# A change to a kernel

A Trainium2 kernel in Tile. Each change is traced through the code before it is run; then its result is given, and at the end why.

## The inputs

From the reference program:

~~~python
kernel_name = 'mk_perceiver_d4_seqx_r4_c9b012'
~~~

The reference program's inputs, by name, type and shape:

~~~text
x: float32 [32, 32, 256]
ctx_768: float32 [32, 257, 192]
L0_xattn_Wq: float32 [256, 256]
L0_xattn_bq: float32 [256]
L0_xattn_Wk: float32 [192, 256]
L0_xattn_bk: float32 [256]
L0_xattn_Wv: float32 [192, 256]
L0_xattn_bv: float32 [256]
L0_xattn_Wo: float32 [256, 256]
L0_xattn_bo: float32 [256]
L0_attn_Wq: float32 [256, 256]
L0_attn_Wk: float32 [256, 256]
L0_attn_Wv: float32 [256, 256]
L0_attn_Wo: float32 [256, 256]
L0_attn_Wqp: float32 [256, 256]
L0_attn_Wkp: float32 [256, 256]
L0_attn_lambda_raw: float32 [16]
L0_ffn_gate_w: float32 [256, 8]
L0_ffn_gate_b: float32 [8]
L0_ffn_w1: float32 [8, 256, 1024]
L0_ffn_b1: float32 [8, 1024]
L0_ffn_w2: float32 [8, 1024, 256]
L0_ffn_b2: float32 [8, 256]
L1_xattn_Wq: float32 [256, 256]
L1_xattn_bq: float32 [256]
L1_xattn_Wk: float32 [192, 256]
L1_xattn_bk: float32 [256]
L1_xattn_Wv: float32 [192, 256]
L1_xattn_bv: float32 [256]
L1_xattn_Wo: float32 [256, 256]
L1_xattn_bo: float32 [256]
L1_attn_w_qkv: float32 [256, 768]
L1_attn_w_out: float32 [256, 256]
L1_attn_b_out: float32 [256]
L1_attn_gamma: float32 [256]
L1_attn_beta: float32 [256]
L1_ffn_gate: float32 [256, 16]
L1_ffn_W1: float32 [16, 256, 512]
L1_ffn_b1: float32 [16, 512]
L1_ffn_W2: float32 [16, 512, 256]
L1_ffn_b2: float32 [16, 256]
L2_xattn_Wq: float32 [256, 512]
L2_xattn_Wk: float32 [192, 512]
L2_xattn_Wv: float32 [192, 512]
L2_xattn_Wo: float32 [512, 256]
L2_xattn_bo: float32 [256]
L2_attn_attention_mask: int32 [4, 512]
L2_attn_ln_attn_g: float32 [256]
L2_attn_ln_attn_b: float32 [256]
L2_attn_Wq: float32 [256, 256]
L2_attn_bq: float32 [256]
L2_attn_Wk: float32 [256, 256]
L2_attn_bk: float32 [256]
L2_attn_Wv: float32 [256, 256]
L2_attn_bv: float32 [256]
L2_attn_ln_conv_g: float32 [256]
L2_attn_ln_conv_b: float32 [256]
L2_attn_conv_w: float32 [256, 64, 4]
L2_attn_conv_b: float32 [256]
L2_attn_ln_boom_g: float32 [256]
L2_attn_ln_boom_b: float32 [256]
L2_attn_Wb: float32 [1024, 256]
L2_attn_bb: float32 [1024]
L2_attn_Wu: float32 [256, 1024]
L2_attn_bu: float32 [256]
L2_ffn_Wr: float32 [256, 8]
L2_ffn_br: float32 [8]
L2_ffn_W1: float32 [8, 256, 256]
L2_ffn_b1: float32 [8, 256]
L2_ffn_W2: float32 [8, 256, 256]
L2_ffn_b2: float32 [8, 256]
L3_xattn_Wq: float32 [256, 256]
L3_xattn_bq: float32 [256]
L3_xattn_Wk: float32 [192, 256]
L3_xattn_bk: float32 [256]
L3_xattn_Wv: float32 [192, 256]
L3_xattn_bv: float32 [256]
L3_attn_Wq: float32 [256, 16, 16]
L3_attn_Wk: float32 [256, 16, 16]
L3_attn_Wv: float32 [256, 16, 16]
L3_attn_Wout: float32 [16, 16, 256]
L3_ffn_qw: float32 [256, 256]
L3_ffn_qb: float32 [256]
L3_ffn_kw: float32 [256, 64]
L3_ffn_kb: float32 [64]
L3_ffn_vw: float32 [256, 64]
L3_ffn_vb: float32 [64]
L3_ffn_ow: float32 [256, 256]
L3_ffn_ob: float32 [256]
L3_ffn_gate_w: float32 [256, 8]
L3_ffn_w1: float32 [8, 256, 512]
L3_ffn_w2: float32 [8, 512, 256]
L3_ffn_norm1_w: float32 [256]
L3_ffn_norm2_w: float32 [256]
~~~

## The kernel

This version passes the check below. Parts that the changes do not touch are left out, as marked.

~~~python
from contextlib import ExitStack
import concourse.bass as bass
import concourse.tile as tile
from concourse import mybir
from concourse.masks import make_identity
from concourse._compat import with_exitstack
F32 = mybir.dt.float32
U32 = mybir.dt.uint32
I32 = mybir.dt.int32
AF = mybir.ActivationFunctionType
ALU = mybir.AluOpType
AX = mybir.AxisListType
# ... lines 13 to 45 left out
class Kernel:
# ... lines 47 to 117 left out
    def setup(self):
# ... lines 119 to 126 left out
        for i in range(NT):
            xi = self.t(self.const, [P, D], f"x{i}")
            nc.sync.dma_start(xi, a["x"][i * P : (i + 1) * P, :])
            self.x.append(xi)
# ... lines 131 to 176 left out
    def part_last(self, g):
        nc = self.nc
        for ctx, last, m in ((self.ctxA, self.lastA, 4), (self.ctxB, self.lastB, 2)):
            v = ctx.rearrange("p (b k) -> p b k", k=LK)[:, g * m : (g + 1) * m, :]
            by = last[:, g * m : (g + 1) * m]
            nc.vector.tensor_copy(by.unsqueeze(2), v[:, :, LK - 1 : LK])
            nc.vector.tensor_tensor(v, v, by.unsqueeze(2).to_broadcast([P, m, LK]), ALU.subtract)
        for odd in range(2):
            r = slice(64 * odd, 64 * odd + 64)
            nc.vector.tensor_copy(
                self.lastZ[r, 4 * g : 4 * g + 4].rearrange("p (i o) -> p o i", o=2)[:, odd], self.lastB[r, 2 * g : 2 * g + 2]
            )
    def made_early(self, L):
        nc, pre = self.nc, f"L{L}_xattn_"
        self.kb, self.vb = (self.t(self.const, [P, 2, B], n, 1) for n in ("kb", "vb"))
        wk, wv = (self.load_wc(self.a[pre + n]) for n in ("Wk", "Wv"))
        def steps(bs, place, queue):
            if bs[0] == 0:
                self.of_last(self.kb, wk, 0, B, pre + "bk")
                yield
            for b0 in bs[::2]:
                pss = [self.mm_ps() for _ in range(2)]
                for f in range(2):
# ... lines 200 to 206 left out
                    if f == 0:
                        yield
                yield
# ... lines 210 to 213 left out
                yield
            if bs[0] == 0:
                self.of_last(self.vb, wv, 0, B, self.value_bias(L))
                yield
# ... lines 218 to 226 left out
            self.mm(ps[:, 0 : b1 - b0], w[:, 1, fs], self.lastZ[:, b0:b1], False, True)
            self.nc.scalar.activation(out[:, f, b0:b1], ps[:, 0 : b1 - b0], AF.Identity, bias=self.col(bias, f))
    def transpose_tile(self, src, dst, c0, gb=None):
        nc = self.nc
        tp = self.tp_ps()
        for c in range(2):
            nc.tensor.transpose(tp[:, c * P : (c + 1) * P], src[:, c * P : (c + 1) * P], self.ident)
        if gb is None:
            self.copy(dst[:, :, c0 : c0 + P], tp[:, 0:256].rearrange("p (c t) -> p c t", c=2))
        else:
            for c in range(2):
                nc.vector.tensor_scalar(
                    dst[:, c, c0 : c0 + P], tp[:, c * P : (c + 1) * P], self.col(gb[0], c), self.col(gb[1], c), ALU.mult, ALU.add
                )
    def norm(self, src, dst=None):
        nc = self.nc
        mv = self.t(self.small, [P, HT, 2], "mv")
        for i in range(HT):
            st = self.t(self.small, [P, 6], "st")
            nc.vector.bn_stats(st, src[i])
            nc.vector.bn_aggr(mv[:, i, :], st)
        rstd = self.rsqrt(mv[:, :, 1], HT, EPS)
        out = []
        for i in range(HT):
            h = dst[i] if dst else self.t(self.act, [P, D], "h", 4)
            nc.vector.tensor_scalar(h, src[i], mv[:, i, 0:1], rstd[:, i : i + 1], ALU.subtract, ALU.mult)
            out.append(h)
        return out
    def norm_half(self, hf, dst=None, gb=None, src=None):
        src = src or self.x
        hT = self.t(self.act, [P, 2, 512], "hT", 3)
        s = slice(hf * HT, (hf + 1) * HT)
        for i, h in enumerate(self.norm(src[s], dst[s] if dst else None)):
            self.transpose_tile(h, hT, i * P, gb)
        return hT
    def norm_T(self, src, dst=None, gb=None):
        return [self.norm_half(hf, dst, gb, src) for hf in range(NH)]
    def project_T(self, dst, hT, w, nc_out, bias=None, func=AF.Identity):
        for f in range(nc_out):
            ps = self.mm_ps()
            for c in range(2):
                self.mm(ps, w[:, c, f * P : (f + 1) * P], hT[:, c, :], c == 0, c == 1)
            if bias is None and func is AF.Identity:
                self.copy(dst[:, f, :], ps)
            elif bias is None:
                self.nc.scalar.activation(dst[:, f, :], ps, func)
            else:
                self.nc.scalar.activation(dst[:, f, :], ps, func, bias=self.col(bias, f))
    def project_out(self, aT, w, n_in):
        ps = self.mm_ps()
        for c in range(n_in):
            self.mm(ps[:, 0:D], aT(c), w[:, c, :], c == 0, c == n_in - 1)
        return ps[:, 0:D]
    def add_row(self, row):
        for i in range(NT):
            self.nc.gpsimd.tensor_tensor(self.x[i], self.x[i], row, ALU.add)
    def softmax_row(self, src, p, g, scale, mx, sm):
        self.nc.scalar.activation(p[:, g, :], src, AF.Exp, bias=mx[:, g : g + 1], scale=scale, accum_out=sm[:, g : g + 1])
    def xattn_heads(self, L, clip=None, ready=False, between=None):
        nc, a, tc = self.nc, self.a, self.tc
        scale = 0.25
        pre = f"L{L}_xattn_"
        wq = self.load_w(a[pre + "Wq"])
        wk, wv = self.load_wc(a[pre + "Wk"]), self.load_wc(a[pre + "Wv"])
        wo = self.load_w(a[pre + "Wo"])
        bo = self.load_row(pre + "bo")
        if L == 0:
            for g in range(2, 8):
                self.load_ctx_group(g, nc.sync)
        with ExitStack() as st:
            outer = st.enter_context(tc.tile_pool(name=f"xo{L}", bufs=2))
            hT = []
            aT = [self.t(outer, [P, 2, 512], "aT", 2) for _ in range(NH)]
            bq = self.t(outer, [P, 2, 2], "bq", 1)
            kb, vb = (self.kb, self.vb) if ready else (self.t(outer, [P, 2, B], n, 1) for n in ("kb", "vb"))
            def queries(pool, hf):
                q = self.t(pool, [P, 2, 16, 2, S], "qx", 2)
                for f in range(2):
                    ps = self.mm_ps()
                    for c in range(2):
# ... lines 307 to 312 stand in the diff
                    hT.append(self.t(self.act, [P, 2, 512], "hT", 3))
                    for i, hi in enumerate(h):
                        tp = self.tp_ps()
                        for c in range(2):
                            nc.tensor.transpose(tp[:, c * P : (c + 1) * P], hi[:, c * P : (c + 1) * P], self.ident)
                        nc.scalar.copy(hT[-1][:, :, i * P : (i + 1) * P], tp[:, 0:256].rearrange("p (c t) -> p c t", c=2))
                turned(self.norm(self.x[half[0]]))
                at = COL_AT[pre + "bq"]
                nc.vector.tensor_tensor(
                    bq, self.cols[:, at].unsqueeze(2).to_broadcast([P, 2, 2]), self.parity.unsqueeze(1).to_broadcast([P, 2, 2]), ALU.mult
                )
                nc.vector.reduce_sum(heads, self.cst("hm16").rearrange("p (r e) -> p r e", e=2), axis=AX.X)
                if between:
                    between()
                if L == 0:
# ... lines 328 to 338 stand in the diff
                    nc.vector.tensor_tensor(
                        v[:, f], v[:, f], vb[:, f, hf * 16 : hf * 16 + 16].unsqueeze(2).to_broadcast([P, 16, S]), ALU.add
                    )
            def project(hf):
# ... lines 343 to 349 stand in the diff
                def last_scores(b0, b1):
                    n = b1 - b0
                    if not ready:
                        self.of_last(kb, wk, b0, b1, pre + "bk")
                    prod = self.t(pool, [P, 2, 8, 2, S], "prod", 1)
                    for f in range(2):
                        nc.gpsimd.tensor_tensor(
                            prod[:, f].rearrange("p b e s -> p b (e s)"),
                            qx[b0 // 16][:, f, b0 % 16 : b0 % 16 + n].rearrange("p b e s -> p b (e s)"),
                            kb[:, f, b0:b1].unsqueeze(2).to_broadcast([P, n, 2 * S]), ALU.mult,
                        )
                    yield
                    ps = self.mm_ps()
                    for b in range(n):
                        for f in range(2):
                            self.mm(ps[64 * f : 64 * f + 64, 4 * b : 4 * b + 4], prod[:, f, b, :, :], heads)
                    nc.scalar.activation(
                        last[:, b0 // 2 : b1 // 2].rearrange("p i r o -> p i o r"),
                        ps[:, 0 : 4 * n].rearrange("p (i o r) -> p i o r", o=2, r=4), AF.Copy, scale=scale,
                    )
                    yield
                def keys(i):
                    if ready:
                        kt = self.t(pool, [P, 2, 2, 256], "kt", 3)
                        for o in range(2):
                            nc.sync.dma_start(kt[:, o], self.kT[2 * i + o].rearrange("p (f k) -> p f k", f=2))
                        return kt.rearrange("p o f k -> p f o k")
                    kt = self.t(pool, [P, 2, 2, 256], "kt", 2)
                    pss = [self.mm_ps() for _ in range(2)]
                    for f in range(2):
                        fs, at = slice(f * P, (f + 1) * P), slice(f * 256, f * 256 + 256)
                        for o, ps in enumerate(pss):
                            k0 = (2 * i + o) * LK
                            self.mm(ps[:, at], wk[:, 0, fs], self.ctxA[:, k0 : k0 + 256], True, False)
                        for o, ps in enumerate(pss):
                            r = slice(64 * o, 64 * o + 64)
                            self.mm(ps[:, at], wk[r, 1, fs], self.ctxB[r, i * LK : i * LK + 256], False, True)
                    for o, ps in enumerate(pss):
                        (nc.scalar.copy if o else nc.vector.tensor_copy)(kt[:, :, o], ps.rearrange("p (f k) -> p f k", f=2))
                    return kt
                def values(i):
                    v = self.t(pool, [P, 2, 2, D], "v", 3)
                    pss = [self.mm_ps() for _ in range(2)]
                    for j in range(2):
                        for o, ps in enumerate(pss):
                            k0 = (2 * i + o) * LK + j * P
                            self.mm(ps[:, j * D : (j + 1) * D], self.ctxA[:, k0 : k0 + P], wv[:, 0, :], True, False)
                        for o, ps in enumerate(pss):
                            r, k0 = slice(64 * o, 64 * o + 64), i * LK + j * P
                            self.mm(ps[:, j * D : (j + 1) * D], self.ctxB[r, k0 : k0 + P], wv[r, 1, :], False, True)
                        if j == 1 and ready:
                            yield v
                        if j == 1:
                            for o, ps in enumerate(pss):
                                nc.scalar.copy(v[:, o], ps.rearrange("p (j d) -> p j d", j=2))
                        yield v
                def scores(i, kt):
                    scs = [self.sc_ps(), self.sc_ps()]
                    for o in range(2):
                        for f in range(2):
                            for r in range(4):
                                rs, b = slice(32 * r, 32 * r + 32), 2 * i + o
                                self.mm(
                                    scs[r // 2][64 * f : 64 * f + 64, r % 2, o * 256 : o * 256 + 256],
                                    qx[b // 16][rs, f, b % 16, :, :], kt[rs, f, o, :],
                                )
                    return scs
                def maxima(i, k, sc):
                    less = self.t(self.small, [P, 2, 2], "less")
                    la, mx = (v[:, i, 2 * k : 2 * k + 2, :] for v in (last, most))
                    nc.vector.reduce_max(mx, sc.rearrange("p r (o k) -> p r o k", o=2), axis=AX.X)
                    nc.vector.scalar_tensor_tensor(mx, mx, scale, la, ALU.mult, ALU.add)
                    nc.vector.tensor_tensor(mx, mx, la, ALU.max)
                    nc.vector.tensor_tensor(less, la, mx, ALU.subtract)
                    return less
                def exponentials(i, k, sc, less):
                    p = self.t(pool, [P, 2, 2, 256], "p", 4)
                    for g in range(2):
                        for o in range(2):
                            nc.scalar.activation(
                                p[:, g, o, :], sc[:, g, o * 256 : o * 256 + 256], AF.Exp, bias=less[:, g, o : o + 1], scale=scale,
                                accum_out=sums[:, i, 2 * k + g, o : o + 1],
                            )
                    nc.scalar.activation(less, less, AF.Exp)
                    return p
                def over_sums(i, k, less, p, engines=(nc.vector, nc.gpsimd)):
                    sm = sums[:, i, 2 * k : 2 * k + 2, :]
                    nc.vector.tensor_tensor(sm, sm, less, ALU.add)
                    r = self.t(self.small, [P, 2, 2], "over")
                    nc.vector.reciprocal(r, sm)
                    for g, eng in enumerate(engines):
                        eng.tensor_tensor(p[:, g], p[:, g], r[:, g].unsqueeze(2).to_broadcast([P, 2, 256]), ALU.mult)
                def turn(o, ps_, copies=(nc.vector.tensor_copy,) * 2):
                    pT = self.t(pool, [P, 2, 4, P], "pT", 2)
                    for j in range(2):
                        tp = self.tp_ps()
                        for r in range(4):
                            nc.tensor.transpose(tp[:, r * P : (r + 1) * P], ps_[r // 2][:, r % 2, o, j * P : (j + 1) * P], self.ident)
                        copies[j](pT[:, j].rearrange("p r t -> p (r t)"), tp)
                    return pT
                def weigh(o, pT, v):
                    ps = self.mm_ps()
                    for f in range(2):
                        for j in range(2):
                            for r in range(4):
                                rs = slice(32 * r, 32 * r + 32)
                                self.mm(
                                    ps[rs, f * 64 : f * 64 + 64], v[:, o, j, f * P + 32 * r : f * P + 32 * r + 32],
                                    pT[:, j, r, f * 64 : f * 64 + 64], j == 0, j == 1,
                                )
                    return ps
                def own(b, ps):
                    src = ps[:, 0:P].rearrange("p (f e s) -> p e f s", f=2, e=2)
                    tmp = self.t(pool, [P, 2, S], "own", 2)
                    dst = aT[b // 16].rearrange("p f (b s) -> p f b s", s=S)[:, :, b % 16, :]
                    nc.vector.tensor_scalar(tmp, src[:, 0], self.parity[:, 0:1], None, ALU.mult)
                    nc.vector.scalar_tensor_tensor(dst, src[:, 1], self.parity[:, 1:2], tmp, ALU.mult, ALU.add)
                def of_keys_ready():
                    kts = [keys(0), keys(1)]
                    early = {n: last_scores(b0, b0 + 8) for n, b0 in ((2, 8), (6, 16), (10, 24))}
                    first = last_scores(0, 8)
                    next(first)
                    *_, v = values(0)
                    next(first)
                    done = held = None
                    for i in range(B // 2 + 2):
                        now, more = i < B // 2, i + 1 < B // 2
                        if now:
                            scs = scores(i, kts.pop(0))
                        if i + 2 < B // 2:
                            kts.append(keys(i + 2))
                        if held:
                            o1 = weigh(1, *held[1:])
                        if more:
                            vs = values(i + 1)
                            next(vs)
                        if now:
                            ls = [maxima(i, 0, scs[0])]
                            ps_ = [exponentials(i, 0, scs[0], ls[0])]
                        if held:
                            own(2 * held[0] + 1, o1)
                        if i in early:
# ... lines 492 to 497 stand in the diff
                            next(vs)
                        if now:
                            ps_.append(exponentials(i, 1, scs[1], ls[1]))
                            over_sums(i, 0, ls[0], ps_[0], (nc.gpsimd,) * 2)
                        if done:
                            pT1 = turn(1, done[1], (nc.vector.tensor_copy, nc.scalar.copy))
                        if more:
                            new_v = next(vs)
                        if i in early:
                            next(early[i])
                        if done:
                            o0 = weigh(0, pT0, done[2])
                            own(2 * done[0], o0)
                            held = (done[0], pT1, done[2])
                        else:
                            held = None
                        if now:
                            over_sums(i, 1, ls[1], ps_[1])
                        if i == 9:
                            add_last(0)
                        done = (i, ps_, v) if now else None
                        v = new_v
                    add_last(1)
                def of_keys_made():
                    early = {n: last_scores(b0, b0 + 8) for n, b0 in ((2, 8), (6, 16), (10, 24))}
                    first = last_scores(0, 8)
                    next(first)
                    kt = keys(0)
                    *_, v = values(0)
                    next(first)
                    new_v = v
                    done = held = None
                    for i in range(B // 2 + 2):
                        now, more = i < B // 2, i + 1 < B // 2
                        if now:
                            scs = scores(i, kt)
                        if held:
                            o1 = weigh(1, *held[1:])
                        if now:
                            ls = [maxima(i, 0, scs[0])]
                            ps_ = [exponentials(i, 0, scs[0], ls[0])]
                        if held:
# ... lines 540 to 545 stand in the diff
                            next(early[i])
                        if i in (8, 14):
                            self.of_last(vb, wv, i // 14 * 16, i // 14 * 16 + 16, self.value_bias(L))
                        if i == 9:
                            add_last(0)
                        if done:
                            pT0 = turn(0, done[1])
                        if more:
                            kt = keys(i + 1)
                            vs = values(i + 1)
                            next(vs)
                        if now:
                            ps_.append(exponentials(i, 1, scs[1], ls[1]))
                            over_sums(i, 0, ls[0], ps_[0])
                        if done:
                            pT1 = turn(1, done[1])
                            o0 = weigh(0, pT0, done[2])
                        if i in early:
                            next(early[i])
                        if more:
                            new_v = next(vs)
                        if done:
                            own(2 * done[0], o0)
                            held = (done[0], pT1, done[2])
                        else:
                            held = None
                        if now:
                            over_sums(i, 1, ls[1], ps_[1])
                            done = (i, ps_, v)
                            v = new_v
                        else:
                            done = None
                        if i == 10 and not clip:
                            project(0)
# ... lines 580 to 586 stand in the diff
                    junk = self.t(pool, [P, 128], "junk", 1)
                    flat = lambda v: v.rearrange("p i r o -> p (i r o)")
                    for n, (v, by, op) in enumerate(((most, clip, ALU.is_le), (most, 200.0 - clip, ALU.is_ge), (sums, 3e38, ALU.is_le))):
                        nc.vector.tensor_scalar(junk, flat(v), by, 0.0, op, ALU.add, accum_out=good[:, n : n + 1])
                    nc.vector.reduce_sum(good[:, 3:4], good[:, 0:3], axis=AX.X)
                    ps = self.mm_ps()
                    self.mm(ps[:, 0:1], self.ones, good[:, 3:4])
                    flag = self.tu(self.small, [P, 1], "flag", 1)
                    nc.vector.tensor_scalar(flag, ps[:, 0:1], 3.0 * P * 128 - 0.5, None, ALU.is_lt)
            if clip:
                again = nc.values_load(flag[0:1, 0:1], min_val=0, max_val=1, skip_runtime_bounds_check_because="a comparison's result")
                with tc.If(again > 0), tc.tile_pool(name=f"xg{L}", bufs=2) as pool:
                    self.xattn_guarded(pool, [queries(pool, hf) for hf in range(NH)], kb, wk, wv, aT, clip)
                    for hf in range(NH):
                        add_last(hf)
                project(0)
            project(1)
    def xattn_guarded(self, pool, qx, kb, wk, wv, aT, clip):
        nc = self.nc
        scale = 0.25
        guard = self.nan_guard(wv, pool)
        def keys_values(i):
            bs = (2 * i, 2 * i + 1)
            rows = (slice(0, 64), slice(64, P))
            kts = [self.t(pool, [P, 2, LK], "kt", 4) for _ in bs]
            vs = [self.t(pool, [P, 2, D], "v", 4) for _ in bs]
            for f in range(2):
                fs = slice(f * P, (f + 1) * P)
                pss = [self.mm_ps() for _ in bs]
                for b, ps in zip(bs, pss):
                    self.mm(ps[:, 0:LK], wk[:, 0, fs], self.ctxA[:, b * LK : (b + 1) * LK], True, False)
                for r, ps in zip(rows, pss):
                    self.mm(ps[:, 0:LK], wk[r, 1, fs], self.ctxB[r, i * LK : (i + 1) * LK], False, True)
                for b, ps, kt in zip(bs, pss, kts):
                    nc.scalar.activation(kt[:, f, :], ps[:, 0:LK], AF.Identity, bias=kb[:, f, b : b + 1])
            pss = [self.mm_ps() for _ in bs]
            for j in range(2):
                for b, ps in zip(bs, pss):
                    k0 = b * LK + j * P
                    self.mm(ps[:, j * D : (j + 1) * D], self.ctxA[:, k0 : k0 + P], wv[:, 0, :], True, False)
                for r, ps in zip(rows, pss):
                    k0 = i * LK + j * P
                    self.mm(ps[:, j * D : (j + 1) * D], self.ctxB[r, k0 : k0 + P], wv[r, 1, :], False, True)
            for ps, v in zip(pss, vs):
                self.copy(v, ps.rearrange("p (j d) -> p j d", j=2))
            return kts, vs
        def front(b, kt):
            q = qx[b // 16]
            out = []
            scs = [self.sc_ps(), self.sc_ps()]
            for f in range(2):
                for r in range(4):
                    rs = slice(32 * r, 32 * r + 32)
                    self.mm(scs[r // 2][64 * f : 64 * f + 64, r % 2, 0:LK], q[rs, f, b % 16, :, :], kt[rs, f, :])
            for k, sc in enumerate(scs):
                p = self.t(pool, [P, 2, LK], "p", 4)
                mx = self.t(self.small, [P, 2], "mx")
                sm = self.t(self.small, [P, 2], "sm")
                src = sc[:, :, 0:LK]
                src = guard["clip"](2 * b + k, src, p, clip / scale, mx)
                nc.vector.tensor_scalar(mx, mx, -scale, None, ALU.mult)
                for g in range(2):
                    self.softmax_row(src[:, g, :], p, g, scale, mx, sm)
                nc.vector.reciprocal(sm, sm)
                nc.vector.tensor_scalar(p[:, 0, 0:256], p[:, 0, 0:256], sm[:, 0:1], None, ALU.mult)
                nc.gpsimd.tensor_tensor(p[:, 1, 0:256], p[:, 1, 0:256], sm[:, 1:2].to_broadcast([P, 256]), ALU.mult)
                out.append(p)
            return out
        def back(b, ps_, v, o):
            pT = self.t(pool, [P, 2, 4, P], "pT", 2)
            for j in range(2):
                tp = self.tp_ps()
                for r in range(4):
                    nc.tensor.transpose(tp[:, r * P : (r + 1) * P], ps_[r // 2][:, r % 2, j * P : (j + 1) * P], self.ident)
                self.copy(pT[:, j], tp.rearrange("p (r t) -> p r t", r=4))
            for f in range(2):
                for j in range(2):
                    for r in range(4):
                        rs = slice(32 * r, 32 * r + 32)
                        out = o[rs, (b % 2 * 2 + f) * 64 : (b % 2 * 2 + f + 1) * 64]
# ... lines 667 to 674 left out
        before = None
# ... lines 676 to 690 left out
    def value_bias(self, L):
        return "L1_xattn_bv_" if L else "L0_xattn_bv"
# ... lines 693 to 761 left out
    def xattn_turned(self):
# ... lines 763 to 767 left out
        with ExitStack() as st:
# ... lines 769 to 778 left out
            def queries(n, f, uA, uB):
                ts = slice(n % 2 * TQ, n % 2 * TQ + TQ)
                ps = self.mm_ps()
                for c in range(2):
                    self.mm(ps[:, 0:TQ], wq[:, c, f * P : (f + 1) * P], hT[n // 2][:, c, ts], c == 0, c == 1)
                q = self.t(pool, [P, TQ], "q", 2)
                nc.scalar.copy(q, ps[:, 0:TQ])
                yield
                ps = self.sc_ps()
                for e, es in enumerate(heads):
                    self.mm(ps[:, e, 0:TQ], wkT[es, f, 0:P], q[es, :])
                for o in range(2):
                    for e, es in enumerate(heads):
                        qs = q[es, :].rearrange("p (i o s) -> p o i s", o=2, s=S)[:, o]
                        self.mm(ps[64 * o : 64 * o + 64, e, TQ : TQ + P], wkT[es, f, P:DC], qs)
                hs = slice(2 * f, 2 * f + 2)
                nc.vector.tensor_copy(uB[:, :, hs, :].rearrange("p b e s -> p e b s"), ps[:, :, TQ : TQ + P].rearrange("p e (b s) -> p e b s", s=S))
                nc.scalar.copy(uA[:, :, hs, :].rearrange("p b e s -> p e b s"), ps[:, :, 0:TQ].rearrange("p e (b s) -> p e b s", s=S))
                yield
# ... lines 798 to 846 left out
            def values(n, uA, uB):
# ... lines 848 to 863 left out
                yield
                ps = [self.project_out(lambda c: oT[:, c, t * P : (t + 1) * P], wo, 4) for t in range(2)]
                yield
                for t in range(2):
                    self.onto_x(2 * n + t, ps[t])
                yield
            eng = mybir.EngineType
            with tc.manual_schedule(engines={eng.PE, eng.DVE, eng.Activation}):
                us = [fresh()]
                first = [queries(0, f, *us[0]) for f in range(4)]
                next(first[0])
                for f in range(4):
                    if f < 3:
                        next(first[f + 1])
                    next(first[f])
                before = None
                vals = None
                for m in range(NQ * 4 + 4):
# ... lines 882 to 887 left out
                    if now and n + 1 < NQ:
                        if i == 0:
                            us.append(fresh())
                        more = queries(n + 1, i, *us[n + 1])
                        next(more)
# ... lines 893 to 900 left out
                    if now:
                        less.append(maxima(sc[:, 1, :]))
                        got.append(exponentials(sc[:, 1, :], less[1]))
                    if i == 1 and n >= 1:
                        next(vals)
                    if more:
                        next(more)
                    if now:
                        over_sums(*got[0], less[0])
                    if i == 2 and n >= 1:
                        next(vals)
                    if before:
                        means(before[0], before[1], *us[before[0]], rows, pTs)
                    if i == 2 and n >= 1:
                        next(vals)
# ... lines 916 to 1030 left out
    def attention(self, pool, wv, bv, wo, soften, causal, end):
# ... lines 1032 to 1077 left out
        before = []
        def step(*args):
# ... lines 1080 to 1082 left out
            if got:
                before.append(got)
# ... lines 1085 to 1124 left out
    def l0_attn(self):
# ... lines 1126 to 1135 left out
        with ExitStack() as st:
# ... lines 1137 to 1143 left out
            def phases(n):
# ... lines 1145 to 1158 left out
                yield parts
# ... lines 1160 to 1163 left out
                yield
                for k, name in enumerate(("Wqp", "Wkp")):
                    nc.scalar.activation(th[:, k], project(name), AF.Tanh)
                yield
# ... lines 1168 to 1170 left out
                yield
# ... lines 1172 to 1176 left out
                yield
                nc.scalar.activation(amp, amp, AF.Ln)
                yield
                nc.gpsimd.tensor_tensor(amp, amp, more, ALU.add)
                nc.scalar.activation(more, amp, AF.Square)
                yield
# ... lines 1183 to 1190 left out
                yield
# ... lines 1192 to 1195 left out
                for back in (back_q, *back_k):
# ... lines 1197 to 1199 left out
                    by.append(ps.rearrange("p (f t) -> p f t", f=2))
                yield
# ... lines 1202 to 1205 left out
                yield
# ... lines 1207 to 1210 left out
                yield
# ... lines 1212 to 1218 left out
                yield
            def attend(n, i, parts):
# ... lines 1221 to 1237 left out
                yield
# ... lines 1239 to 1248 left out
                yield
                nc.scalar.activation(p, p, AF.Exp, scale=0.25)
                yield
# ... lines 1252 to 1254 left out
                yield
                pT = self.t(pool, [P, 512], "spT", 2)
                nc.vector.transpose(pT, p.rearrange("p h k -> p (h k)"))
                yield
# ... lines 1259 to 1265 left out
                yield
# ... lines 1267 to 1273 left out
                yield
                ps = self.project_out(lambda c: oT[:, c, :], w["Wo"], 2)
                yield
                self.onto_x(2 * n + i, ps)
                yield
# ... lines 1279 to 1281 left out
            with tc.manual_schedule(engines={eng.PE, eng.DVE, eng.Activation}):
                def step(*gs):
                    for g in gs:
                        if g is not None:
                            next(g, None)
                ph = phases(0)
                parts = [next(ph)]
                step(ph, ph, fl, ph, fl)
                hT.append(self.norm_half(1))
                step(fl, ph, fl, ph, fl)
                nx = phases(1)
                parts.append(next(nx))
                step(fl, ph, fl, nx, ph, fl, nx, ph, fl, nx, ph, fl, nx, ph, fl, nx, fl, ph, fl)
                before = None
                for n in range(NQ):
# ... lines 1297 to 1304 left out
                    if n + 2 < NQ:
                        nx = phases(n + 2)
                        parts.append(next(nx))
# ... lines 1308 to 1395 left out
    def top(self, pool, lg, E, k, before=None):
# ... lines 1397 to 1408 left out
        before = self.t(pool, [P, n, E], "top_n", 1) if before is None else before
        nc.vector.reduce_sum(before, gt, axis=AX.X)
# ... lines 1411 to 1451 left out
        before = None
# ... lines 1453 to 1481 left out
        r.lg, r.comb, r.rank, r.before, r.kept = (self.t(pool, W, n, 1) for n in ("lg", "comb", "rank", "before", "kept"))
# ... lines 1483 to 1494 left out
        rank, before = r.rank[:, half, :], r.before[:, half, :]
# ... lines 1496 to 1512 left out
        to = self.t(pool, W, "pl_to", 1)
# ... lines 1514 to 1579 left out
    def experts(self, pool, r, H, w1, w2, b1, func, acc, b2=None):
# ... lines 1581 to 1618 left out
        def numbers():
# ... lines 1620 to 1623 left out
            number.append(e)
# ... lines 1625 to 1648 left out
        for s in range(2):
            numbers()
            firsts.append(load_first(s))
            if s == 0:
                seconds.append(load_second(s))
        for s in range(2):
            xss.append(load_rows(s))
        seconds.append(load_second(1))
        before = None
        for s, (nj, n) in enumerate(r.caps):
            rows = nj * n
            xs, (wa, b1s, b2r), wb = xss[s], firsts[s], seconds[s]
            if s + 2 < E:
                numbers()
                xss.append(load_rows(s + 2))
# ... lines 1664 to 1693 left out
            if s + 2 < E:
                firsts.append(load_first(s + 2))
                seconds.append(load_second(s + 2))
# ... lines 1697 to 1728 left out
    def l0_ffn(self):
        a, tc = self.a, self.tc
        net = (1024, a["L0_ffn_w1"], a["L0_ffn_w2"], "L0_ffn_b1", AF.Gelu, self.x, a["L0_ffn_b2"])
        with tc.tile_pool(name="f0r", bufs=1) as outer:
# ... lines 1733 to 1736 left out
            for hf in range(NH):
                half = slice(hf * HT, (hf + 1) * HT)
                hT.append(self.norm_half(hf, r.h))
# ... lines 1740 to 1759 left out
    def l1(self):
        a, tc = self.a, self.tc
        net = (512, a["L1_ffn_W1"], a["L1_ffn_W2"], "L1_ffn_b1", AF.Relu, self.x, a["L1_ffn_b2"])
        with tc.tile_pool(name="f1r", bufs=1) as outer:
# ... lines 1764 to 1769 left out
            def done(hf):
                half = slice(hf * HT, (hf + 1) * HT)
                hT.append(self.norm_half(hf, r.h))
# ... lines 1773 to 1799 left out
    def l2_attn(self):
# ... lines 1801 to 1805 left out
        with ExitStack() as st:
# ... lines 1807 to 1843 left out
            for t in range(NT):
                got = []
                for w, n in ((wq, "bq"), (wk, "bk"), (wv, "bv")):
# ... lines 1847 to 1851 left out
                    got.append(o)
# ... lines 1853 to 1883 left out
    def l3_ffn(self):
# ... lines 1885 to 1889 left out
        with tc.tile_pool(name="f3r", bufs=1) as outer:
# ... lines 1891 to 1898 left out
            def done(hf):
# ... lines 1900 to 1902 left out
                hT2.append(t)
# ... lines 1904 to 1999 left out
~~~

## The check

Each version is built for the chip and then run in the instruction-level simulator with its race detector on. The run must end, and the outputs must be finite and agree with the reference within bounds. A version can fail by a data race, a semaphore race, a deadlock, NaN or inf, wrong values, a read of memory that it has not written, or a refusal by the build. The simulator fills memory that was never written with NaN and refuses most reads of bytes that still belong to an earlier tile. Tile gives a tile its slot at its first write; tiles of one tag take their slots in the order in which the code first writes them, while other ready work may be reordered; a deadlock over slots is found when the kernel is built. The race detector takes semaphore waits and drains, with what follows from them, as order. Queue order serves between TensorE's matmuls and transposes, except in the row-tile case below; on another engine it does not order a compute instruction's write after an earlier compute instruction's read, whatever the distance. It also counts as data races, when nothing orders them, two engines on one PSUM bank and 32-partition quadrant, reads included; two matmuls from different row tiles of one tiling mode into one bank and quadrant; and two Pool instructions in which different Q7 cores both read or both write the same 16 partitions, the cores being counted from each operand's start partition. A wait on an engine's compute instruction covers its earlier compute instructions. Most reads of SBUF or PSUM bytes last written under another tensor's name are refused, padding included.

## Change 1, to the kernel above

~~~diff
--- before.py
+++ after.py
@@ -307,6 +307,7 @@
                         self.mm(ps, wq[:, c, f * P : (f + 1) * P], hT[hf][:, c, :], c == 0, c == 1)
                     self.parted(q, f, ps, self.col(pre + "bq", f), bq[:, f, 1:2])
                 return q
+            qx = []
             def head(pool):
                 half = [slice(hf * HT, (hf + 1) * HT) for hf in range(NH)]
                 def turned(h):
@@ -328,11 +329,13 @@
                     self.part_last(0)
                 h = self.norm(self.x[half[1]])
                 self.add_row(bo)
-                q0 = queries(pool, 0)
+                qx.append(queries(pool, 0))
+                yield
                 turned(h)
+                qx.append(queries(pool, 1))
                 if L == 0:
                     self.part_last(1)
-                return [q0, queries(pool, 1)]
+                yield
             def add_last(hf):
                 v = aT[hf].rearrange("p f (b s) -> p f b s", s=S)
                 for f in range(2):
@@ -343,7 +346,6 @@
                 for i in range(HT):
                     self.onto_x(hf * HT + i, self.project_out(lambda c: aT[hf][:, c, i * P : (i + 1) * P], wo, 2))
             with tc.tile_pool(name=f"xa{L}", bufs=2) as pool:
-                qx = []
                 W = [P, B // 2, 4, 2]
                 last, most, sums = (self.t(pool, W, n, 1) for n in ("last", "most", "sums"))
                 heads = self.t(pool, [P, 4], "heads", 1)
@@ -492,6 +494,8 @@
                             next(early[i])
                         if now:
                             ls.append(maxima(i, 1, scs[1]))
+                        if i == 0:
+                            next(both)
                         if done:
                             pT0 = turn(0, done[1], (nc.scalar.copy, nc.vector.tensor_copy))
                         if more:
@@ -540,6 +544,8 @@
                             own(2 * held[0] + 1, o1)
                         if now:
                             ls.append(maxima(i, 1, scs[1]))
+                        if i == 0:
+                            next(both)
                         if L == 0 and i in (0, 1, 3, 4, 6, 7):
                             self.part_last(2 + i - i // 3)
                         if i in early:
@@ -580,7 +586,8 @@
                     add_last(1)
                 eng = mybir.EngineType
                 with tc.manual_schedule(engines={eng.PE, eng.DVE, eng.Activation}):
-                    qx += head(pool)
+                    both = head(pool)
+                    next(both)
                     (of_keys_ready if ready else of_keys_made)()
                 if clip:
                     good = self.t(self.small, [P, 4], "good", 1)
~~~

### Trace

**Step 1. The hunks in order.**
- Hunk 1: `qx = []` moves up to `xattn_heads` scope. It is a Python list and owns no memory.
- Hunk 2: `head` becomes a generator. Its first part ends after `qx.append(queries(pool, 0))`. Its second part holds `turned(h)` for half 1 (tag "hT", `tp_ps` tiles), `queries(pool, 1)` (tag "qx", `mm_ps`) and, at L == 0, `part_last(1)` (ctxA, ctxB, lastA, lastB, lastZ).
- Hunk 3: the old `qx = []` goes.
- Hunk 4: `of_keys_ready` runs `next(both)` at i == 0 after the second `maxima`.
- Hunk 5: `of_keys_made` does the same, ahead of its own `part_last(2 + i - i // 3)`.
- Hunk 6: `both = head(pool)`, `next(both)`, then the loop function.

**Step 2. Names and generator mechanics.** Are `qx` and `both` bound at each use? `qx` is bound before `head`, and the closures `last_scores` and `scores` read the same list. `both` is a local assigned before `(of_keys_ready if ready else of_keys_made)()`. Each run makes two `next` calls, and `head` has two yields, so no StopIteration is raised. The guarded path passes its own list of queries. The names hold.

**Step 3. Does anything read `qx[1]` before it exists?** `scores(i, ...)` uses `qx[b // 16]` with b = 2i + o. At i = 0, b is 0 and 1, index 0. At i = 7, b is 14 and 15, index 0. At i = 8, b = 16, index 1. `last_scores(8, 16)` uses index 0; `last_scores(16, 24)` starts at i = 6 and uses index 1. The list has two entries from i = 0 on, so this closes. `queries(pool, 1)` reads `hT[1]`, which `turned(h)` appends just before it.

**Step 4. Tiles held longer.** Four "h" tiles of half 1 now live until i = 0. The tag has 4 slots (`self.t(self.act, [P, D], "h", 4)`), and half 0's tiles are consumed by the first `turned` before half 1 is written. No printed line between the two parts allocates another "h". "hT" has 3 slots and this function takes two. "qx" has 2 slots for its two tiles.

`add_row(bo)` changes x after `norm` has read it, as before, and `turned` reads h rather than x.

**Step 5. PSUM slots at the new place.** Can the moved work starve itself? In `of_keys_made` at i = 0, `done` and `held` are None and `values(1)` has not begun. Outstanding are the two score tiles, whose readers `maxima` and `exponentials` take no data from the new block, and the new block asks for no `sc_ps` tile. The `mm_ps` and `tp_ps` tiles of `values(0)` and `first` have their readers already issued.

In `of_keys_ready`, `next(vs)` comes first, so two `mm_ps` tiles of `values(1)` are open while `queries(1)` asks for one per f. Their later matmuls and copies stand behind it on the manually scheduled engines. The slot counts are in lines left out. The made path needs more than two tiles itself: there `vs = values(i + 1)` and `next(vs)` leave two open, and `o0 = weigh(0, pT0, done[2])` takes a third before `new_v = next(vs)` brings their copies. If the same allocator serves both paths, each `queries` tile finds a slot and is read at once by `parted`. No deadlock is shown by the printed lines.

**Step 6. Who needs `part_last(1)`, as to ctx?** `part_last(g)` subtracts the last row in place from ctxA batches 4g to 4g+3 and from ctxB columns 2g to 2g+1. Group 1 is batches 4 to 7, pairs i = 2 and 3. Before the loop, `keys(0)` and `values(0)` read batches 0 and 1, group 0. At i = 0 `keys(1)` reads batches 2 and 3, still group 0. At i = 1 `keys(2)` reads batches 4 and 5, after `next(both)`. The in-place subtraction is in time.

**Step 7. Who needs `part_last(1)`, as to the last rows?** The same call writes lastA and lastB for group 1 through `nc.vector.tensor_copy(by.unsqueeze(2), v[:, :, LK - 1 : LK])` with `by = last[:, g * m : (g + 1) * m]`. That is lastA[:, 4:8] and lastB[:, 2:4]. It also writes `self.lastZ[r, 4 * g : 4 * g + 4]`, columns 4 to 7, alternate columns per partition half.

The reader is `last_scores(b0, b1)`: `if not ready: self.of_last(kb, wk, b0, b1, pre + "bk")`. In `of_keys_made`, `first = last_scores(0, 8)` and `next(first)` stand before the loop. L == 0 takes this path, since the line `if L == 0 and i in (0, 1, 3, 4, 6, 7)` occurs only there. So `of_last(kb, wk, 0, 8, ...)` is traced right after the first part of `head`, which ran `part_last(0)` alone.

It prints `self.mm(ps[:, 0 : b1 - b0], w[:, 1, fs], self.lastZ[:, b0:b1], False, True)`, which reads lastZ[:, 0:8]. Columns 0 to 3 are written; columns 4 to 7 wait for `part_last(1)` at i = 0. Its flags `False, True` show an opening matmul in the lines left out; with `w[:, 1]` and lastZ being the ctxB part, its partner would be `w[:, 0]` with lastA[:, 0:8].

**Step 8. Could scheduling repair that order?** Tile derives dependencies from traced order. The read comes first, so the later write becomes a write-after-read that waits for it. PE and DVE are also under `manual_schedule`. No schedule puts group 1's copy ahead of this read.

**Step 9. What lies in those columns.** lastZ keeps zeros in the half each batch does not use, so it is presumably cleared in setup; that line is left out. Then its columns 4 to 7 would give zero. lastA is written in the printed lines only by `part_last`, four columns per group, and needs no clearing. L == 0 is the first use, so lastA[:, 4:8] would be memory never written, NaN-filled. The activation puts it into kb[:, :, 4:8]; `prod` and `last` for batches 4 to 7 follow.

Were lastA cleared too, kb would be just the bias there and the scores of batches 4 to 7 would be finite and wrong.

**Step 10. Later groups.** `early[2]` is `last_scores(8, 16)` and needs groups 2 and 3. These are written at i = 0 (2 + 0 - 0) and i = 1 (2 + 1 - 0), before i = 2. `early[6]` needs groups 4 and 5, written at i = 3 and 4. `early[10]` needs 6 and 7, written at i = 6 and 7. `of_last(vb, ..., 0, 16)` at i = 8 is late enough. Only the first call is cut off.

**Step 11. Weighing.** The premature `of_last(kb, wk, 0, 8)` is certain on every schedule. The likeliest first symptom is a read of never-written lastA[:, 4:8], with NaN second and wrong values third if that buffer is cleared in an unseen line. A slot deadlock in the ready path is a small remainder. The forecast is a refused read of unwritten memory.

Verdict before the run: it reads memory that it has not written, or goes out of bounds (chance of passing: 3 in 100).

### Result

The version read memory that it had not written, or went out of bounds.

~~~text
RuntimeError: Attempt to read data for sbuf tensor lastA_58_156 (id: 28) accessed memory that's partially uninitialized
~~~

## Trying a fix

Step 7 found this fault: the message's lastA is the buffer whose columns 4 to 7 that step leaves unwritten. The repair must run `part_last(1)` before `first = last_scores(0, 8)` is advanced; the first part of `head` does so while half 1's turn and queries stay deferred.

~~~diff
--- before.py
+++ after.py
@@ -331,9 +331,9 @@
                 self.add_row(bo)
                 qx.append(queries(pool, 0))
+                if L == 0:
+                    self.part_last(1)
                 yield
                 turned(h)
                 qx.append(queries(pool, 1))
-                if L == 0:
-                    self.part_last(1)
                 yield
             def add_last(hf):
~~~

Groups 0 and 1 are both written before `of_last(kb, wk, 0, 8, ...)` is traced, so lastA and lastZ are complete over columns 0 to 7. Later groups keep their order. The remaining risk is a hidden slot deadlock: the ready path holds two `mm_ps` tiles of `values(1)` while `queries(pool, 1)` takes another. The made path likewise needs a third tile at `weigh`, so a shared allocator likely has room. Chance of passing: 88 in 100.

The patched version passed the check.

The run confirms that the columns of groups 0 and 1 are in place before `of_last` reads them, and that the slots suffice on the paths built; the patched version was not run on a chip. The patch cures the fault. It gives up the deferral of `part_last(1)` into the loop, while `turned(h)` and `queries(pool, 1)` stay deferred.

## Why change 1 failed

What decides the case is traced order: a write traced after a read waits for that read and cannot supply it. In the kernel before the change, `head` ran whole, `part_last(1)` included, before either loop function.

A chip could be harmed (not run): it would take whatever bytes lie in those columns as last rows, giving wrong `kb`, `last` and `most` for batches 4 to 7. `less` is `la` minus a maximum that contains `la`, so finite bytes of moderate size would drop out of the probabilities apart from rounding. NaN, inf or huge values would not, and with `clip` set `most` also feeds the check that chooses the guarded path.

The trace in hindsight. Steps 7 and 8 decided it, and both hold. For a cleared lastA, the wrong scores of step 9 hold of `last` and `most` only, and the wrong values of step 11 overlook that `la` cancels in `less`: the probabilities would differ only by rounding, unless `most` changes the clip check. The result settles the doubt of step 9: lastA was not cleared in setup. The lastA matmul in step 7 was inferred from the flags `False, True`; the message bears out that lastA is read. Step 9's cleared lastZ and step 5's slot counts rested on left-out lines. The patched version keeps both `next(both)` placements and passes, which speaks against a slot deadlock there.

To carry over. When a preparation step is split into a generator and part of it is deferred into a loop, list every reader of what the deferred part writes, including calls made before the loop, and compare the column range each one reads with what has been written by then.
